# A change to a kernel

A Trainium2 kernel in raw Bass. Each change is traced through the code before it is run; then its result is given, and at the end why.

## The inputs

The reference program's inputs, by name, type and shape:

~~~text
x: float32 [64, 32, 256]
cond_2048: float32 [64, 256]
L0_cond_W_ih: float32 [256, 768]
L0_cond_W_hh: float32 [256, 768]
L0_cond_b_ih: float32 [768]
L0_cond_b_hh: float32 [768]
L0_attn_Wq: float32 [2048, 256]
L0_attn_Wk: float32 [2048, 256]
L0_attn_Wv: float32 [2048, 256]
L0_attn_Wo: float32 [256, 2048]
L0_attn_gq: float32 [128]
L0_attn_gk: float32 [128]
L0_cond2_b: float32 [256]
L0_ffn_w_gate: float32 [1024, 256]
L0_ffn_w_up: float32 [1024, 256]
L0_ffn_w_down: float32 [256, 1024]
L0_ffn_ln_weight: float32 [1024]
L1_cond_W_emb: float32 [256, 512]
L1_cond_b_emb: float32 [512]
L1_cond_g_norm: float32 [256]
L1_cond_W_qkv: float32 [256, 768]
L1_cond_g_q: float32 [16]
L1_cond_g_k: float32 [16]
L1_cond_W_out: float32 [256, 256]
L1_attn_gamma: float32 [256]
L1_attn_Wq: float32 [256, 2048]
L1_attn_Wkv: float32 [256, 256]
L1_attn_Wo: float32 [2048, 256]
L1_ffn_w_fc: float32 [1024, 256]
L1_ffn_w_proj: float32 [256, 1024]
~~~

## The kernel

This version passes the check below. Parts that the changes do not touch are left out, as marked.

~~~python
from contextlib import ExitStack
import numpy as np
import concourse.bass as bass
from concourse import mybir
F32 = mybir.dt.float32
BF16 = mybir.dt.bfloat16
I32 = mybir.dt.int32
ALU = mybir.AluOpType
ACT = mybir.ActivationFunctionType
AX = mybir.AxisListType
P = 128
B, T, D = 64, 32, 256
KD = D // P
H, HD = 16, 128
CD = 16
F = 1024
# ... lines 17 to 22 left out
HU = H // 2
UNITS = 2 * NA
HT = 4
QK_TILES = HU
V_TILES = H * HD // 512
TILES = QK_TILES
PAIRS = GA * HU // HT
HP = HU // PAIRS
BLK = 64
NBLK = 2 * F * D // BLK // P
QMAX = 15
SHRINKS = np.linspace(0.4, 1.0, 16)
NS = len(SHRINKS)
PIECES = 8
PC = NBLK * BLK // PIECES
PB = NBLK // PIECES
GROUP = 4
NG = NS // GROUP
GROUPS = PIECES * NG
# ... lines 42 to 45 left out
class Tally:
    def __init__(self, sem, per_trip):
        self.sem, self.per_trip, self.n = sem, per_trip, 0
    def raised_by(self, ins):
        self.n += 1
        ins.then_inc(self.sem, 1)
        return ins
# ... lines 53 to 57 left out
def layers(nc, io, out):
    with ExitStack() as ctx:
# ... lines 60 to 74 left out
        cols = sb("cols", [P, 18])
        kmask = sb("kmask", [P, 10])
        w_big = sb("w_big", [P, 4, KD * H * HD])
        gru_mem = sb("gru_mem", [P, 2 * H * TA])
        work = sb("work", [P, 13312])
# ... lines 80 to 84 left out
        ffn_mem = sb("ffn_mem", [P, 4 * F])
        gate_q = ffn_mem[:, 0:F].bitcast(BF16).rearrange("p (k n) -> p k n", k=KD)
        up_q = ffn_mem[:, F:2 * F].bitcast(BF16).rearrange("p (k n) -> p k n", k=KD)
        down_q = ffn_mem[:, 2 * F:3 * F].bitcast(BF16).rearrange("p (k n) -> p k n", k=KF)
        ln_row = ffn_mem[:, 3 * F:4 * F]
        fc_t = ffn_mem[:, 0:2 * F].rearrange("p (k n) -> p k n", k=KD)
        proj_t = ffn_mem[:, 2 * F:4 * F].rearrange("p (k n) -> p k n", k=KF)
        v_dram = nc.dram_tensor("value_rows", (B, T, H * HD), F32, kind="Internal").ap()
        v_by_group = v_dram.rearrange("(r b) t n -> (b t) r n", b=GB)
        w5_dram = nc.dram_tensor("w5_dequantised", (P, NBLK * BLK), F32, kind="Internal").ap()
        film = sb("film", [P, 2, KD, B])
        stats = sb("stats", [P, 448])
        psum = ctx.enter_context(nc.psum_tensor("psum", [P, 8, 512], F32))
        def bank(b):
            return psum[:, b, :]
        def bank_bf(b):
            return psum[:, b, :].bitcast(BF16)
        taps = sb("taps", [P, KD, B])[:, :, :]
        mask = trig[:, 0, :]
        cos_q, sin_q = trig[:, 1, :], trig[:, 2, :]
        cos_k, sin_k, cos_k2, sin_k2 = (trig[:, j, :] for j in range(3, 7))
        GK0, B0, BE0, GN0, GM0, WM0 = 0, 2, 4, 8, 10, 12
        carve_at = [0]
        def carve(area, n):
            o = carve_at[0]
            carve_at[0] += n
            return area[:, o:o + n]
        x_steps = carve(gru_mem, KD * T * B).rearrange("p (k n) -> p k n", k=KD)
        w_ih = carve(gru_mem, KD * 3 * D).rearrange("p (k n) -> p k n", k=KD)
        w_hh = carve(gru_mem, KD * 3 * D).rearrange("p (k n) -> p k n", k=KD)
        gates = carve(gru_mem, 2 * P)
        change = carve(gru_mem, P)
        h_rows = carve(gru_mem, 2 * P).rearrange("p (u d) -> p u d", u=2)
        carve_at[0] = 0
        bias_rows = x_res[0:4].rearrange("p g d -> p (g d)")[:, 0:4 * P]
        bias_pick = stats[0:4, 0:P]
        cand = probs_t[:, 0, :]
        w_emb = sb("w_emb", [P, KD * 2 * D])
        raw = gru_mem[:, 4096:6144], gru_mem[:, 6144:8192], work[:, 10752:12800]
        abs_sums = stats[:, 440:443]
        w5 = work[:, 0:NBLK * BLK]
        w5_tmp = [area.rearrange("p (j n) -> p j n", j=GROUP) for area in
                  (work[:, 4096:4096 + GROUP * PC], work[:, 8704:8704 + GROUP * PC], ffn_mem[:, 0:GROUP * PC],
                   work[:, 10752:10752 + GROUP * PC])]
        w5_abs = ffn_mem[:, 2048:2048 + PC], probs_t[:, 1:5, :].rearrange("p e n -> p (e n)")
        late = W5_PARTS[-1][0]
        def w5_piece(q):
            return gru_mem[:, (q - late) * PC:(q - late + 1) * PC] if q >= late else w5[:, q * PC:(q + 1) * PC]
        err = ffn_mem[:, 2560:2560 + NS * PB].rearrange("p (s b) -> p s b", s=NS)
        pick = ffn_mem[:, 2688:2688 + NS * PB].rearrange("p (s b) -> p s b", s=NS)
        bases = ffn_mem[:, 2816:2816 + NBLK * BLK // PC * PB]
        amax, base, inv_base, best_err, best_shr, inv_shr, scale5 = \
            (ffn_mem[:, 2880 + PB * j:2880 + PB * (j + 1)] for j in range(7))
        def blocks(ap):
            return ap.rearrange("p (b e) -> p b e", e=BLK)
        def per_block(ap):
            return ap.unsqueeze(2).broadcast_to([P, PB, BLK])
        v_stage = w_emb[:, 0:2 * 512].rearrange("p (s n) -> p s n", s=2)
        qk_t = work[:, 512:4608].rearrange("p (s h n) -> p s h n", s=2, h=HU)
        v_tok = work[:, 4608:6656].rearrange("p (g n) -> p g n", g=GA)
        sq = work[:, 6656:8704].rearrange("p (u n) -> p u n", u=4)
        att = work[:, 8704:9216].rearrange("p (e j) -> p e j", j=T)
        head_ss = work[:, 9216:9216 + TA]
        p_rows = work[:, 9728:10240]
        att_t = work[:, 10240:10752].rearrange("p (e i) -> p e i", i=T)
        o_t = gru_mem[:, 0:H * TA].rearrange("p (h n) -> p h n", h=H)
        qk_ms = stats[:, 0:32]
        qk_r = stats[:, 32:64]
        row_max = stats[:, 64:80]
        row_sum = stats[:, 80:96]
        x_t = work[:, 10752:11264].rearrange("p (k n) -> p k n", k=KD)
        y_t = work[:, 11264:11776].rearrange("p (k n) -> p k n", k=KD)
        y_tok = work[:, 11776:12288].rearrange("p (g n) -> p g n", g=GA)
        yq = work[:, 12288:12544].bitcast(BF16)
        yq_t = work[:, 12544:12800].bitcast(BF16).rearrange("p (k n) -> p k n", k=KD)
        sil = work[:, 12800:13312]
        def hidden_bufs(area):
            return (area[:, 0:1024], area[:, 1024:2048], area[:, 2048:2560].bitcast(BF16),
                    area[:, 2560:3072].bitcast(BF16).rearrange("p (f n) -> p f n", f=KF), area[:, 3072:4096])
        hid_of = [hidden_bufs(gru_mem[:, 4096:8192]), hidden_bufs(w_big[:, 3, :])]
# ... lines 165 to 177 left out
        xn = work[:, 0:512].rearrange("p (g n) -> p g n", g=GA)
        first_rows = xn
        xn_t = work[:, 512:1024].rearrange("p (k n) -> p k n", k=KD)
        c_qk = work[:, 1024:2048].rearrange("p (g n) -> p g n", g=GA)
        c_sq = work[:, 2048:3072].rearrange("p (g n) -> p g n", g=GA)
        k_blocks = work[:, 3072:5120].rearrange("p (k b h j) -> p k b h j", k=KD, b=GB, h=HU)
        c_v = work[:, 5120:6144].rearrange("p (g h d) -> p g h d", g=GA, h=H)
        c_q_t = work[:, 6144:6656].rearrange("p (g k n) -> p g k n", g=GA, k=KD)
        c_p = work[:, 6656:7168]
        c_o = work[:, 7168:7424].rearrange("p (k n) -> p k n", k=KD)
        c_att = work[:, 7680:8704].rearrange("p (g e j) -> p g e j", g=GA, j=T)
# ... lines 189 to 197 left out
        xl = work[:, 8704:9216].rearrange("p (g n) -> p g n", g=GA)
        xl_t = work[:, 9216:9728].rearrange("p (k n) -> p k n", k=KD)
        k_rot = work[:, 9728:10240].rearrange("p (s n) -> p s n", s=2)
        v1 = sb("v1", [P, GA, HD])
        mask_bf = sb("mask_bf", [P, T], BF16)
        p1_t = work[:, 10496:11520].rearrange("p (g n) -> p g n", g=GA)
        r_att = work[:, 11520:12544].rearrange("p (g e j) -> p g e j", g=GA, j=T)
# ... lines 205 to 207 left out
        x3_buf = work[:, 12544:13056].rearrange("p (g n) -> p g n", g=GA)
# ... lines 209 to 222 left out
        shr_pre, shr_raised, shr_cut, rest_on, sq_on, w5_based, w5_on, shr_err, in_step, out_step = \
            (tally(n, k) for n, k in (("shr_pre", 1), ("shr_raised", NG), ("shr_cut", NG), ("rest_on", NG), ("sq_on", NG),
                                      ("w5_based", 1), ("w5_on", 1), ("shr_err", NG), ("in_step", 4), ("out_step", 10)))
# ... lines 226 to 237 left out
        soft_step, gain_on = tally("soft_step", 7), tally("gain_on", 0)
# ... lines 239 to 278 left out
        def ffn1(c):
            if isinstance(c, int) and c == NA - 1:
                return x_c, *(work[:, j * 512:(j + 1) * 512].rearrange("p (k n) -> p k n", k=KD) for j in range(2))
# ... lines 282 to 298 left out
        def _(sp):
# ... lines 300 to 302 left out
            sp.dma_start(w5[:, 0:PC], io["w5"][:, 0:PC]).then_inc(w5_first_in, 16)
            sp.dma_start(w5[:, PC:], io["w5"][:, PC:]).then_inc(w5_in, 16)
            sp.dma_start(x_steps[:, :, 4 * B:], io["x_steps"][:, :, 4 * B:])\
                .then_inc(steps_in, 16)
            for dst, src in ((trig[:], "trig"), (cols[:, 0:12], "cols"), (ln_row, "ln_row"),
                             (kmask[:], "kmask"), (shrink_tab[:], "shrinks")):
# ... lines 309 to 319 left out
            def store_w5(n):
# ... lines 321 to 324 left out
                sp.dma_start(w5_dram[:, begin * PC:end * PC], gru_mem[:, 0:(end - begin) * PC] if begin == late else
                             w5[:, begin * PC:end * PC]).then_inc(w5_out, 16)
            def load_values(unit, chunk, u):
                sp.dma_start(v_tok, v_by_group[:, bass.ds(chunk * GA, GA), u * HU * HD:(u + 1) * HU * HD])\
# ... lines 329 to 340 left out
            sp.wait_ge(shr_err.sem, GROUPS - 3)
# ... lines 342 to 344 left out
            sp.wait_ge(shr_err.sem, GROUPS)
# ... lines 346 to 362 left out
            def last_chunk(i):
# ... lines 364 to 380 left out
                for n in range(PIECES):
# ... lines 382 to 414 left out
        def _(pe):
# ... lines 416 to 434 left out
            def value_tile(pair, n, parts=range(KD)):
# ... lines 436 to 440 left out
                for k in parts:
                    for j in range(2):
                        mm = pe.matmul(bank(4 + n)[j * B:(j + 1) * B, :], h_all[:, k, :, 2 * pair + j],
                                       w_big[:, 2, k * H * HD + n * 512:k * H * HD + (n + 1) * 512],
# ... lines 445 to 464 left out
            def emb():
# ... lines 466 to 470 left out
                film_sum.raised_by(mm)
            pe.wait_ge(const_in, 16 * 5)
            def qk_tiles(i, u, tiles):
                for n in tiles:
# ... lines 475 to 477 left out
                    for o in range(HP):
                        at = (u * HU + pair * HP + o) * HD
                        for k in range(KD):
                            mm = pe.matmul(bank(n % 2)[:, o * TA:(o + 1) * TA],
                                           w_big[:, s, k * H * HD + at:k * H * HD + at + HD],
# ... lines 483 to 513 left out
            def outputs(unit):
                pe.wait_ge(p_on.sem, unit + 1)
                pe.wait_ge(v_in, 16 * unit + 16)
                for n in range(PAIRS):
# ... lines 518 to 520 left out
                    for h in range(HT):
                        e = half * HT + h
                        mm = pe.matmul(bank(4 + n % 2)[:, h * P:(h + 1) * P], v_tok[:, g, e * HD:(e + 1) * HD],
                                       probs_t[:, g * HU + e, :], start=True, stop=True)
# ... lines 525 to 580 left out
            def chunk(i, tail, ffn):
# ... lines 582 to 624 left out
                if first:
                    pe.wait_ge(raw_sum_on.sem, 3)
                    pe.wait_ge(v_kept.sem, V_TILES * T // 2)
                    raw_sum_all.raised_by(pe.matmul(bank(7)[:, 0:3], ones[:], abs_sums, start=True, stop=True))
# ... lines 629 to 649 left out
            def last_chunk(i):
# ... lines 651 to 688 left out
                residual(i, (0,), range(0, HU))
# ... lines 690 to 693 left out
                residual(i, (1,), range(0, HU))
# ... lines 695 to 700 left out
                residual(i, (0,), range(HU, H))
                gate_up(c, 2)
                residual(i, (1,), range(HU, H))
# ... lines 704 to 721 left out
            def turn_w5(tiles):
                for n in tiles:
# ... lines 724 to 727 left out
                    w5_turned.raised_by(mm)
# ... lines 729 to 746 left out
            def cond_scores(c, g):
                pe.wait_ge(ct_on.sem, GA * c + g + 1)
                for k in range(KD):
                    for b in range(GB):
                        rows = slice(b * T, (b + 1) * T)
                        mm = pe.matmul(bank(cs_bank(g))[rows, k * HU * T:(k + 1) * HU * T].rearrange("p (h j) -> p h j", h=HU),
                                       c_q_t[:, g, k, rows], k_blocks[:, k, b], start=True, stop=True)
                mm.then_inc(cs_sum.sem, 1)
            def cond_outputs(c, g):
                pe.wait_ge(cp_on.sem, GA * c + g + 1)
                for k in range(KD):
                    for s in range(2):
                        for r in range(4):
                            h = HU * k + 2 * r + s
# ... lines 761 to 769 left out
            def q_heads(c, heads):
                for h in heads:
# ... lines 772 to 777 left out
                    for k in range(KD):
                        mm = pe.matmul(bank((h + 2) % 4)[:, 0:TA], wq1[:, k, h * HD:(h + 1) * HD], xl_t[:, k, :],
# ... lines 780 to 838 left out
            def chunk1(i, cond, rot, ffn, prep, late):
# ... lines 840 to 842 left out
                if isinstance(i, int) and i == 1:
                    pe.wait_ge(w5_kept.sem, PIECES)
# ... lines 845 to 854 left out
                if rot:
                    pe.wait_ge(xlt_on.sem, i + 1)
                    for j in range(2):
                        for k in range(KD):
                            mm = pe.matmul(bank(1)[:, j * TA:(j + 1) * TA], w_kv[:, k, j * HD:(j + 1) * HD], xl_t[:, k, :],
# ... lines 860 to 866 left out
                if rot:
                    for g in range(GA):
                        for k in range(KD):
                            mm = pe.matmul(bank(0)[:, g * HD:(g + 1) * HD], xl_t[:, k, g * P:(g + 1) * P],
                                           w_kv[:, k, 2 * HD:3 * HD], start=(k == 0), stop=(k == KD - 1))
# ... lines 872 to 945 left out
                if begun:
                    pe.wait_ge(w5_again, 16 * PIECES)
                    turn_w5(range(PIECES))
# ... lines 949 to 958 left out
            for n in range(QK_TILES):
# ... lines 960 to 984 left out
        def _(act):
# ... lines 986 to 994 left out
            def absolute(q):
                act.wait_ge(w5_based.sem, q + 1)
                if q >= 2:
                    act.wait_ge(rest_on.sem, NG * (q - 1))
                act.activation(w5_abs[q % 2], w5_piece(q), ACT.Abs).then_inc(shr_pre.sem, 1)
            def raised(n, parts):
                q, g = n // NG, n % NG
                if 0 in parts:
                    act.wait_ge(shr_pre.sem, q + 1)
                    if q:
                        act.wait_ge(shr_err.sem, n - NG + 1)
                for j in parts:
                    ins = act.activation(w5_tmp[g][:, j, :], w5_abs[q % 2], ACT.Identity, bias=magic_col[:],
                                         scale=float(1.0 / SHRINKS[g * GROUP + j]))
                if GROUP - 1 in parts:
                    ins.then_inc(shr_raised.sem, 1)
            def squares(n):
                act.wait_ge(rest_on.sem, n + 1)
                act.activation(w5_tmp[n % NG], w5_tmp[n % NG], ACT.Square).then_inc(sq_on.sem, 1)
            for t in range(T):
                u = t - 1
                act.wait_ge(hid_sum.sem, t + 1)
                act.activation(gates, bank(t % 2)[:, RZ], ACT.Tanh, scale=0.5).then_inc(rz_on.sem, 1)
                if t:
                    raised(t, range(0, 1))
                act.wait_ge(cand_in.sem, 2 * t + 2)
                act.activation(cand, cand, ACT.Tanh).then_inc(cand_on.sem, 1)
                if u >= 2:
                    keep_values(u // 2 - 1, u % 2)
                if t:
                    raised(t, range(1, 2))
                act.wait_ge(h_turned.sem, t + 1)
                act.activation(h_all[:, :, :, t], bank(2)[:, t % 2 * P:(t % 2 + 1) * P].rearrange("p (k b) -> p k b", k=KD),
                               ACT.Copy).then_inc(h_kept.sem, 1)
                if t == 0:
                    absolute(0)
                    raised(0, range(0, 2))
                raised(t, range(2, GROUP))
                if t >= 2:
                    squares(t - 2)
                if t % NG == NG - 1 and t < T - 1:
                    absolute(t // NG + 1)
                if t == NG:
# ... lines 1038 to 1046 stand in the diff
                    act.wait_ge(proj_sum.sem, index + 1)
                    if isinstance(unit, int) and unit == 0:
                        if n < 2:
                            act.wait_ge(w5_out, 16 * (n + 1))
                        if n == 1:
                            act.wait_ge(gain_on.sem, 1)
                    else:
                        act.wait_ge(s_sum.sem, unit * PAIRS - PAIRS + pair + 1)
                    dst = qk_t[:, s, pair * HP:(pair + 1) * HP, :].rearrange("p h n -> p (h n)")
                    if s:
                        act.activation(dst, bank(n % 2), ACT.Copy, scale=cols[:, GK0:GK0 + 1])
                    else:
                        act.activation(dst, bank(n % 2), ACT.Copy)
                    if not (isinstance(unit, int) and unit == 0 and pair < 2):
                        act.wait_ge(pick_sum.sem, unit * PAIRS + pair - 1)
                    act.activation(sq[:, pair % 2 * 2 + s, :], bank(n % 2), ACT.Square).then_inc(proj_kept.sem, 1)
            def keep_sums(unit):
                act.wait_ge(pick_sum.sem, unit * PAIRS + PAIRS)
                act.activation(head_ss, bank(2)[:, 0:TA], ACT.Identity, bias=head_eps[:]).then_inc(ss_kept.sem, 1)
            def keep_means(unit):
                act.wait_ge(ss_turned.sem, unit + 1)
                if not (isinstance(unit, int) and unit == 0):
                    act.wait_ge(r_on.sem, unit)
                act.activation(qk_ms.rearrange("p (n h o) -> p n o h", n=2 * GA, o=HP),
                               bank(2)[:, TA:2 * TA].rearrange("p (n o x) -> p n o x", n=2 * GA, o=HP)[:, :, :, 0:PAIRS],
                               ACT.Copy).then_inc(ms_on.sem, 1)
            def take_scores(unit, n):
                act.wait_ge(s_sum.sem, unit * PAIRS + n + 1)
                if not (isinstance(unit, int) and unit == 0) and n == 0:
                    act.wait_ge(at_on.sem, unit)
                by_group = att_t.rearrange("p (g h) i -> p h g i", g=GA)
                for b in range(GB):
                    q = slice(b * T, (b + 1) * T)
                    src = bank(4 + n % 2)[q, :].rearrange("p (o g i) -> p o g i", o=HP, g=GA)[:, :, :, b * T:(b + 1) * T]
                    ins = act.activation(by_group[q, n * HP:(n + 1) * HP], src, ACT.Copy)
# ... lines 1082 to 1095 left out
            def keep_outputs(unit, u, tiles):
                for n in tiles:
                    g, half = n // 2, n % 2
                    act.wait_ge(pv_sum.sem, unit * PAIRS + n + 1)
                    h0 = u * HU + half * HT
# ... lines 1101 to 1129 left out
            def chunk(i, tail, ffn):
# ... lines 1131 to 1133 left out
                keep_qk(2 * i + 1, (0,))
# ... lines 1135 to 1138 left out
                keep_qk(2 * i + 1, (1,))
# ... lines 1140 to 1144 left out
                keep_qk(2 * i + 1, (2,))
# ... lines 1146 to 1148 left out
                keep_qk(2 * i + 1, (3,))
# ... lines 1150 to 1154 left out
                keep_qk(2 * i + 1, (4,))
# ... lines 1156 to 1158 left out
                keep_qk(2 * i + 1, (5, 6))
                if ffn:
                    keep_x1(c)
                keep_qk(2 * i + 1, (7,))
                if first:
                    act.wait_ge(raw_in, 16 * 3)
                    for j, dst in enumerate((gate_q, up_q, down_q)):
                        raw_sum_on.raised_by(act.activation(dst.rearrange("p a b -> p (a b)"), raw[j], ACT.Abs,
# ... lines 1167 to 1172 left out
                for n in range(PAIRS):
                    take_scores(2 * i + 1, n)
                    keep_qk(2 * i + 2, (n,))
                    if n == 0:
                        keep_means(2 * i + 1)
                keep_qk(2 * i + 2, (4,))
                if ffn:
                    keep_y(c)
                keep_qk(2 * i + 2, (5,))
                exps(2 * i + 1)
                keep_qk(2 * i + 2, (6,))
                spread_probs(2 * i + 1)
                keep_qk(2 * i + 2, (7,))
# ... lines 1186 to 1190 left out
            def last_chunk(i):
# ... lines 1192 to 1202 left out
                keep_qk(v, (0, 1))
                hidden_squares(c - 1, 1)
                exps(u)
                keep_qk(v, (2,))
                keep_x1(c)
                keep_qk(v, (3,))
                spread_probs(u)
                keep_hidden(c - 1, 0)
                keep_qk(v, (4, 5))
                keep_hidden(c - 1, 1)
                row_squares(0)
                keep_qk(v, (6, 7))
# ... lines 1215 to 1251 left out
            def keep_w5(tiles):
                for n in tiles:
# ... lines 1254 to 1261 left out
                    w5_kept.raised_by(act.activation(dst, src, ACT.Copy))
# ... lines 1263 to 1279 left out
            def keep_cond_v(c):
                act.wait_ge(cqkv_sum.sem, 3 * c + 3)
                for g in range(GA):
                    by_pair = bank(4)[:, g * D:(g + 1) * D].rearrange("p (h s d) -> p h s d", s=2, d=CD)
                    for s in range(2):
                        ins = act.activation(c_v[:, g, s::2, s * CD:(s + 1) * CD], by_pair[:, :, s, :], ACT.Copy)
                ins.then_inc(cqkv_kept.sem, 1)
            def keep_cond_turned(c, g):
# ... lines 1288 to 1292 left out
                for h in range(HU):
                    ins = act.activation(k_blocks[:, :, :, h, :], src, ACT.Copy, scale=kmask[:, h:h + 1])
# ... lines 1295 to 1342 left out
            def chunk1(i, cond, rot, ffn, prep, late):
# ... lines 1344 to 1346 left out
                if rot:
                    act.wait_ge(xl_turned.sem, i + 1)
                    for k in range(KD):
                        ins = act.activation(xl_t[:, k, :], bank(0)[:, k * TA:(k + 1) * TA], ACT.Copy,
                                             scale=cols[:, GM0 + k:GM0 + k + 1])
# ... lines 1352 to 1360 left out
                if rot:
                    act.wait_ge(kv_sum.sem, 2 * i + 2)
                    act.activation(v1[:].rearrange("p g n -> p (g n)"), bank(0)[:, 0:GA * HD], ACT.Copy).then_inc(v1_on.sem, 1)
# ... lines 1364 to 1378 left out
                if begun:
                    keep_hidden(e, 0)
                if rot:
                    rot_exps(i, 0)
                    rot_exps(i, 1)
                if begun:
                    keep_hidden(e, 1)
                if cond:
                    cond_exps(ci, 0)
                if rot:
                    keep_rot_outputs(i, 0)
                if cond:
                    spread_cond_probs(ci, 0)
                if rot:
                    keep_rot_outputs(i, 1)
                if cond:
                    cond_exps(ci, 1)
                    keep_cond_outputs(ci, 0)
                    spread_cond_probs(ci, 1)
                    keep_cond_outputs(ci, 1)
                if prep:
                    row_squares(i + 2)
                if rot and not cond:
                    keep_x3(i)
                if begun:
                    keep_w5(range(0, 4))
                if ffn:
                    relus(ni, range(0, 4))
                if prep:
                    scale_rows(i + 2)
                if begun:
                    keep_w5(range(4, PIECES))
                if ffn:
                    relus(ni, range(4, KF))
                if cond:
# ... lines 1414 to 1420 stand in the diff
            keep_values(T // 2 - 1, 1)
            chunk(0, False, False)
            chunk(1, False, True)
            with act.Fori(0, NA - 3) as last:
                chunk(last + 2, True, True)
            last_chunk(NA - 1)
            chunk1(0, True, True, False, True, False)
            chunk1(1, True, True, True, True, False)
            with act.Fori(0, NA - 4) as last:
                chunk1(last + 2, True, True, True, True, True)
            chunk1(NA - 2, True, True, True, False, True)
            chunk1(NA - 1, False, True, True, False, True)
            chunk1(NA, False, False, True, False, False)
        @block.gpsimd
        def _(pool):
            const_on.raised_by(pool.memset(ones[:], 1.0))
            const_on.raised_by(pool.memset(minus_half[:], -0.5))
            const_on.raised_by(pool.memset(magic_col[:], MAGIC))
            const_on.raised_by(pool.memset(rms_eps[:], 1e-6))
            const_on.raised_by(pool.memset(head_eps[:], 1e-5))
            const_on.raised_by(pool.memset(picks[:], 0.0))
            pool.wait_ge(const_on.sem, 6)
            const_on.raised_by(pool.memset(picks[:, PAIRS - 1:PAIRS], 1.0 / HD))
            def times_base(q):
                pool.wait_ge(in_step.sem, in_step.at(q + 1, 0))
                pool.tensor_tensor(blocks(w5_piece(q)), blocks(w5[:, q * PC:(q + 1) * PC]), per_block(inv_base), ALU.mult)\
                    .then_inc(w5_based.sem, 1)
            def times_scale(q):
                piece = w5_piece(q)
                pool.wait_ge(out_step.sem, out_step.at(q + 1, 0))
                pool.tensor_tensor(blocks(piece), blocks(piece), per_block(scale5), ALU.mult).then_inc(w5_on.sem, 1)
            for q in range(3):
                times_base(q)
            for q in range(3, PIECES):
                times_scale(q - 3)
                if q >= late:
                    pool.wait_ge(hid_sum.sem, (q - late + 1) * PC // B + 1)
                times_base(q)
            for q in range(PIECES - 3, PIECES - 1):
                times_scale(q)
            def head_rms(unit):
# ... lines 1462 to 1464 left out
                pool.tensor_tensor(qk_r, qk_ms, minus_half[:, 0:2 * GA * HU], ALU.pow).then_inc(r_on.sem, 1)
# ... lines 1466 to 1504 left out
            pool.wait_ge(rest_on.sem, GROUPS)
            pool.wait_ge(h_on.sem, T)
            pool.memset(probs_t[:], 0.0).then_inc(pads_on.sem, 1)
            times_scale(PIECES - 1)
# ... lines 1509 to 1518 left out
            pads_on.raised_by(pool.memset(c_v, 0.0))
# ... lines 1520 to 1531 left out
        def _(dve):
            def link(ins, step=prep_step, trip=0, fill=None):
                step.raised_by(ins)
                if fill is not None:
                    next(fill, None)
                dve.wait_ge(step.sem, step.at(trip, step.n))
# ... lines 1538 to 1563 left out
            def piece_in(q):
                def slink(ins):
                    link(ins, in_step, q)
                if q:
                    dve.wait_ge(w5_based.sem, q)
                slink(dve.tensor_reduce(amax, blocks(w5[:, q * PC:(q + 1) * PC]), AX.X, ALU.max, apply_absolute_value=True))
                in_step.raised_by(dve.tensor_scalar(bases[:, q * PB:(q + 1) * PB], amax, 1e-8, 1.0 / QMAX, ALU.max, ALU.mult))
# ... lines 1571 to 1573 left out
            def piece_out(q, part):
                def slink(ins):
                    link(ins, out_step, q)
                piece = w5_piece(q)
                if part == 0:
                    dve.wait_ge(shr_err.sem, NG * q + NG)
                    slink(dve.tensor_tensor(err, err, shrinks_sq.unsqueeze(2).broadcast_to([P, NS, PB]), ALU.mult))
                    slink(dve.tensor_reduce(best_err, err.rearrange("p s b -> p b s"), AX.X, ALU.min))
                elif part == 1:
                    slink(dve.tensor_tensor(pick, err, best_err.unsqueeze(1).broadcast_to([P, NS, PB]), ALU.is_gt))
                    slink(dve.scalar_tensor_tensor(pick, pick, 2.0, shrinks.unsqueeze(2).broadcast_to([P, NS, PB]),
                                                   ALU.mult, ALU.add))
                elif part == 2:
                    slink(dve.tensor_reduce(best_shr, pick.rearrange("p s b -> p b s"), AX.X, ALU.min))
                    slink(dve.reciprocal(inv_shr, best_shr))
                    if q:
                        dve.wait_ge(w5_on.sem, q)
                    slink(dve.tensor_tensor(scale5, best_shr, bases[:, q * PB:(q + 1) * PB], ALU.mult))
                elif part == 3:
                    slink(dve.tensor_tensor(blocks(piece), blocks(piece), per_block(inv_shr), ALU.mult))
                else:
                    slink(dve.tensor_scalar(piece, piece, float(QMAX), -float(QMAX), ALU.min, ALU.max))
                    slink(dve.tensor_scalar(piece, piece, MAGIC, MAGIC, ALU.add, ALU.subtract))
                    out_step.end_trip()
            def errors(n):
                g = n % NG
                dve.wait_ge(sq_on.sem, n + 1)
                dve.tensor_reduce(err[:, g * GROUP:(g + 1) * GROUP, :].rearrange("p s b -> p (s b)"),
                                  blocks(w5_tmp[g].rearrange("p j n -> p (j n)")), AX.X, ALU.add).then_inc(shr_err.sem, 1)
            def round_off(n):
                q, g = n // NG, n % NG
                dve.wait_ge(shr_raised.sem, n + 1)
                dve.tensor_scalar(w5_tmp[g], w5_tmp[g], MAGIC + QMAX, MAGIC, ALU.min, ALU.subtract).then_inc(shr_cut.sem, 1)
                dve.wait_ge(shr_cut.sem, n + 1)
                for j in range(GROUP):
                    tmp = w5_tmp[g][:, j, :]
                    ins = dve.scalar_tensor_tensor(tmp, w5_abs[q % 2], -float(1.0 / SHRINKS[g * GROUP + j]), tmp,
                                                   ALU.mult, ALU.add)
                ins.then_inc(rest_on.sem, 1)
            for t in range(T):
                u = t % 2
                q = t // NG
                if t == 0:
                    dve.wait_ge(w5_first_in, 16)
                    piece_in(0)
                dve.wait_ge(rz_on.sem, t + 1)
                dve.scalar_tensor_tensor(cand, gates[:, 0:P], 1.0, bank(u)[:, HN], ALU.add, ALU.mult)\
                    .then_inc(cand_in.sem, 1)
                dve.wait_ge(cand_in.sem, 2 * t + 1)
                dve.scalar_tensor_tensor(cand, cand, 0.5, bank(u)[:, IN], ALU.mult, ALU.add)\
                    .then_inc(cand_in.sem, 1)
                if t % NG == 3 and q >= 1:
                    piece_out(q - 1, 1)
                elif t % NG == 0 and q >= 2:
                    piece_out(q - 2, 3)
                dve.wait_ge(cand_on.sem, t + 1)
                dve.tensor_tensor(change, h_rows[:, u, :], cand, ALU.subtract).then_inc(carry_on.sem, 1)
                dve.wait_ge(carry_on.sem, 2 * t + 1)
# ... lines 1632 to 1654 stand in the diff
                dve.wait_ge(film_sum.sem, 1)
                for m in range(4):
                    src = bank(6)[:, m * B:(m + 1) * B]
                    if m < KD:
                        link(dve.tensor_scalar(film[:, 0, m, :], src, cols[:, BE0 + m:BE0 + m + 1], 1.0, ALU.add, ALU.add))
# ... lines 1660 to 1669 stand in the diff
                link(dve.reciprocal(cols[:, WM0 + 3:WM0 + 6], cols[:, WM0:WM0 + 3]))
                for j, dst in enumerate((gate_q, up_q, down_q)):
                    link(dve.tensor_scalar(raw[j], raw[j], cols[:, WM0 + 3 + j:WM0 + 4 + j], MAGIC, ALU.mult, ALU.add))
                    link(dve.tensor_scalar(raw[j], raw[j], MAGIC, 1.0, ALU.subtract, ALU.min))
                    ternary_on.raised_by(dve.tensor_scalar(dst.rearrange("p a b -> p (a b)"), raw[j], -1.0, None, ALU.max))
            def head_rms(unit):
                dve.wait_ge(ms_on.sem, unit + 1)
                rsqrt(link, qk_r, qk_ms, stats[:, 96:128])
            def soft_in(unit):
                def ulink(ins):
                    link(ins, soft_step, unit)
                dve.wait_ge(s_on.sem, unit * PAIRS + PAIRS)
                if isinstance(unit, int) and unit == UNITS - 1:
                    head_rms(unit)
                else:
                    dve.wait_ge(r_on.sem, unit + 1)
                q_r, k_r = (qk_r.rearrange("p (g s h) -> p g s h", g=GA, s=2)[:, :, s, :].unsqueeze(3)
                            .broadcast_to([P, GA, HU, T]) for s in range(2))
                by_group, by_group_t = (ap.rearrange("p (g h) j -> p g h j", g=GA) for ap in (att, att_t))
                ulink(dve.tensor_tensor(by_group_t, by_group_t, k_r, ALU.mult))
                dve.transpose(att.rearrange("p e j -> p (e j)"), att_t.rearrange("p e i -> p (e i)")).then_inc(at_on.sem, 1)
                dve.wait_ge(at_on.sem, unit + 1)
                ulink(dve.tensor_tensor(by_group, by_group, q_r, ALU.mult))
                ulink(dve.tensor_tensor(att, att, mask.unsqueeze(1).broadcast_to([P, H, T]), ALU.add))
                ulink(dve.tensor_reduce(row_max, att, AX.X, ALU.max))
                dve.tensor_tensor(att, att, per_row(row_max, T), ALU.subtract).then_inc(z_on.sem, 1)
            def soft_out(unit):
                def ulink(ins):
                    link(ins, soft_step, unit)
                dve.wait_ge(e_on.sem, unit + 1)
                ulink(dve.tensor_reduce(row_sum, att, AX.X, ALU.add))
                ulink(dve.reciprocal(row_sum, row_sum))
                ulink(dve.tensor_tensor(att, att, per_row(row_sum, T), ALU.mult))
                soft_step.end_trip()
                if not (isinstance(unit, int) and unit == 0):
                    dve.wait_ge(p_on.sem, unit)
                dve.transpose(p_rows, att.rearrange("p e j -> p (e j)")).then_inc(pt_on.sem, 1)
            def quantise_y(c, flink):
# ... lines 1708 to 1712 left out
                dve.tensor_scalar(gate_a, y_max, 1.0 / INT8, cols[:, WM0:WM0 + 1], ALU.mult, ALU.mult)
                dve.tensor_scalar(up_a, y_max, 1.0 / INT8, cols[:, WM0 + 1:WM0 + 2], ALU.mult, ALU.mult)
# ... lines 1715 to 1736 left out
            def quantise_hidden(c, g, flink):
# ... lines 1738 to 1746 left out
                dve.tensor_scalar(h_as[g], h_max, 1.0 / INT8, cols[:, WM0 + 2:WM0 + 3], ALU.mult, ALU.mult)
# ... lines 1748 to 1760 left out
            def chunk(i, tail, ffn):
                c = i - 1
                first = isinstance(i, int) and i == 0
                def flink(ins):
                    link(ins, ffn_step, c)
                def tail_link(ins):
                    link(ins, hid_step, c - 1)
# ... lines 1768 to 1785 left out
                if ffn:
# ... lines 1787 to 1791 left out
                    conv(c, range(T), x_t, y_t, xt_on, 1, conv_on, cols[:, B0:B0 + KD])
# ... lines 1793 to 1797 left out
            def last_chunk(i):
                c = i - 1
                u, v = 2 * i, 2 * i + 1
                def flink(ins):
                    link(ins, ffn_step, c)
                def tail_link(ins):
                    link(ins, hid_step, c - 1)
                def hlink(ins):
                    link(ins, hid_step, c)
                def clink(ins):
                    link(ins, c_step, 0)
                def conv1(lags):
                    conv(c, lags, x_t, y_t, xt_on, 1, conv_on, cols[:, B0:B0 + KD])
# ... lines 1811 to 1841 left out
                w_out_on.raised_by(ins)
# ... lines 1843 to 1866 left out
                film_rows(1, lambda ins: link(ins, c_step, 1))
                conv_last(range(18, T))
            def conv_last(lags):
                conv(NA - 1, lags, x_t, y_t, xt_on, 1, conv_on, cols[:, B0:B0 + KD])
# ... lines 1871 to 1885 left out
            def cond_rms(c, clink):
                for g in range(GA):
                    dve.wait_ge(csq_on.sem, GA * c + g + 1)
                    dve.tensor_reduce(c_ms[:, 32 * g:32 * g + 32], c_sq[:, g, :].rearrange("p (e d) -> p e d", d=CD),
                                      AX.X, ALU.add).then_inc(css_on.sem, 1)
                dve.wait_ge(css_on.sem, GA * c + GA)
                clink(dve.tensor_scalar(c_ms, c_ms, 1.0 / CD, 1e-6, ALU.mult, ALU.add))
                rsqrt(clink, c_r, c_ms, c_tmp)
            def cond_norm(c, g, clink):
                part = c_qk[:, g, :].rearrange("p (e d) -> p e d", d=CD)
                dve.tensor_tensor(part, part, per_row(c_r[:, 32 * g:32 * g + 32], CD), ALU.mult).then_inc(cqn_on.sem, 1)
# ... lines 1897 to 1961 left out
            def chunk1(i, cond, rot, ffn, prep, late):
                ci, ni = i + 1, i - 1
                def clink(ins):
                    link(ins, c_step, ci)
                def rlink(ins):
                    link(ins, r_step, i)
# ... lines 1968 to 1973 left out
                def elink(ins):
                    link(ins, hid_step, e)
# ... lines 1976 to 1981 left out
                if begun:
                    quantise_y(e, lambda ins: link(ins, ffn_step, e))
# ... lines 1984 to 1986 left out
                if cond:
                    cond_rms(ci, lambda ins: link(ins, c_step, ci, heads))
# ... lines 1989 to 2013 left out
                    cond_soft_in(ci, 0, clink)
                if rot:
                    rot_soft_out(i, 1, rlink)
                if cond:
                    cond_soft_out(ci, 0, clink)
                if begun:
                    add_ffn(e, 1)
                if late:
                    dve.wait_ge(res_on.sem, ni)
                    dve.wait_ge(pj_sum.sem, ni)
                    dve.tensor_tensor(y_buf.rearrange("p g n -> p (g n)"), bank(6),
                                      y_buf.rearrange("p g n -> p (g n)"), ALU.add).then_inc(y_on.sem, 1)
                if cond:
                    cond_soft_in(ci, 1, clink)
                conv2(range(4, 10))
                if cond:
                    cond_soft_out(ci, 1, clink)
                conv2(range(10, T))
                if cond:
                    layer_norm(ci, clink)
                    c_step.end_trip()
                if prep:
                    film_rows(i + 2, lambda ins: link(ins, c_step, i + 2))
                if rot and not cond:
                    add_attention1(i)
                    conv(i, range(T), *ffn1(i)[1:], xt2_on, 1, conv2_on, None)
                if ffn and not cond:
                    dve.wait_ge(y_out, 16 * ni + 16)
                    dve.wait_ge(pj_sum.sem, ni + 1)
                    dve.tensor_tensor(y_buf.rearrange("p g n -> p (g n)"), bank(6),
                                      ffn1(ni)[0].rearrange("p g n -> p (g n)"), ALU.add).then_inc(y_on.sem, 1)
                if rot and cond:
                    if ffn:
                        dve.wait_ge(res_on.sem, ni + 1)
# ... lines 2048 to 2055 stand in the diff
                piece_out(PIECES - 1, part)
            chunk(0, False, False)
            chunk(1, False, True)
            chunk(2, True, True)
            with dve.Fori(0, NA - 4) as last:
                chunk(last + 3, True, True)
            last_chunk(NA - 1)
            chunk1(0, True, True, False, True, False)
            chunk1(1, True, True, True, True, False)
            with dve.Fori(0, NA - 4) as last:
                chunk1(last + 2, True, True, True, True, True)
            chunk1(NA - 2, True, True, True, False, True)
            chunk1(NA - 1, False, True, True, False, True)
            chunk1(NA, False, False, True, False, False)
def trig_tables():
    inv = (1.0 / np.float32(10000.0) ** (np.arange(0, HD, 2, dtype=np.float32) / np.float32(HD))).astype(np.float32)
    angle = np.concatenate([inv, inv])[:, None] * np.arange(T, dtype=np.float32)[None, :]
    cos, sin = np.cos(angle).astype(np.float32), np.sin(angle).astype(np.float32)
    sign = np.where(np.arange(HD) < HD // 2, -1.0, 1.0).astype(np.float32)[:, None]
    scale = np.float32(HD ** -0.5)
    mask = np.where(np.arange(T)[None, :] > (np.arange(P) % T)[:, None], np.float32(NEG), np.float32(0))
    return np.ascontiguousarray(np.stack(
        [mask, cos, sin, cos * scale, sin * sign * scale, -cos * sign * scale, sin * scale], 1).astype(np.float32))
def host_layouts(inp):
    a = {k: np.asarray(v) for k, v in inp.items()}
    x, cond = a["x"], a["cond_2048"]
    def rows(w):
        return np.ascontiguousarray(w.reshape(-1, P, w.shape[1]).transpose(1, 0, 2))
    def flat(w):
        return np.ascontiguousarray(w.reshape(P, -1))
    def col(v):
        return v.reshape(-1, P).T
    def every(v):
        return np.ascontiguousarray(np.broadcast_to(v, (P,) + v.shape))
    wk = a["L1_attn_Wkv"][:, :HD]
# ... lines 2091 to 2095 left out
    return {
# ... lines 2097 to 2107 left out
        "cols": np.ascontiguousarray(np.concatenate(
            [col(a["L0_attn_gq"]), col(a["L0_attn_gk"]), col(a["L0_cond2_b"]), col(a["L1_cond_b_emb"]),
             col(a["L1_cond_g_norm"]), col(a["L1_attn_gamma"])], 1)),
        "kmask": np.concatenate([np.repeat(np.eye(HU, dtype=np.float32), CD, 0), np.tile(a["L1_cond_g_q"], HU)[:, None],
                                 np.tile(a["L1_cond_g_k"], HU)[:, None]], 1),
# ... lines 2113 to 2126 left out
        "W_kv": rows(np.concatenate([wk, np.roll(wk, HD // 2, 1), a["L1_attn_Wkv"][:, HD:]], 1)),
# ... lines 2128 to 2138 left out
~~~

## The check

Each version is built for the chip and then run in the instruction-level simulator with its race detector on. The run must end, and the outputs must be finite and agree with the reference within bounds. A version can fail by a data race, a semaphore race, a deadlock, NaN or inf, wrong values, a read of memory that it has not written, or a refusal by the build. The simulator fills memory that was never written with NaN and refuses most reads of bytes that still belong to an earlier tile.

## Change 1, to the kernel above

~~~diff
--- before.py
+++ after.py
@@ -1038,9 +1038,7 @@
                     act.wait_ge(const_in, 16 * 5)
                     act.activation(mask_bf[:], mask, ACT.Copy)
                     const_on.raised_by(act.activation(ident_bf[:], ident[:], ACT.Copy))
-            squares(GROUPS - 2)
             keep_values(T // 2 - 2, 1)
-            squares(GROUPS - 1)
             def keep_qk(unit, tiles):
                 for n in tiles:
                     index, s, pair = unit * TILES + n, n % 2, n // 2
@@ -1414,7 +1412,11 @@
                     apply_norm(ci)
                 if ffn and cond:
                     keep_residual(ni)
-            keep_qk(0, range(QK_TILES))
+            keep_qk(0, range(0, 2))
+            squares(GROUPS - 2)
+            keep_qk(0, range(2, 4))
+            squares(GROUPS - 1)
+            keep_qk(0, range(4, QK_TILES))
             keep_values(T // 2 - 1, 0)
             act.wait_ge(shr_err.sem, GROUPS)
             keep_sums(0)
@@ -1632,23 +1634,28 @@
                 dve.scalar_tensor_tensor(change, gates[:, P:2 * P], 1.0, change, ALU.add, ALU.mult).then_inc(carry_on.sem, 1)
                 dve.wait_ge(carry_on.sem, 2 * t + 2)
                 dve.scalar_tensor_tensor(h_rows[:, 1 - u, :], change, 0.5, cand, ALU.mult, ALU.add).then_inc(h_on.sem, 1)
-                if t >= 3:
+                if 3 <= t < T - 1:
                     errors(t - 3)
                 if t:
                     round_off(t - 1)
                 if t == 0:
                     dve.wait_ge(w5_in, 16)
                     dve.wait_ge(const_in, 16 * 5)
+                    gain_on.raised_by(dve.tensor_scalar(cols[:, GK0:GK0 + 1], cols[:, GK0:GK0 + 1], cols[:, GK0 + 1:GK0 + 2],
+                                                        HD ** -0.5, ALU.mult, ALU.mult))
+                    link(dve.tensor_scalar(kmask[:, 0:HU], kmask[:, 0:HU], kmask[:, 8:9], kmask[:, 9:10], ALU.mult, ALU.mult))
+                    link(dve.tensor_scalar(kmask[:, 0:HU], kmask[:, 0:HU], CD ** -0.5, None, ALU.mult))
                 if t % NG == 0 and q >= 2:
                     piece_out(q - 2, 4)
                 if t % NG == 1 and q < PIECES - 1:
                     piece_in(q + 1)
                 if t % NG == 2 and q >= 1:
                     piece_out(q - 1, 0)
-                if t % NG == 3 and q >= 1:
+                if t % NG == 3 and 1 <= q < PIECES - 1:
                     piece_out(q - 1, 2)
+            round_off(GROUPS - 1)
+            errors(GROUPS - 4)
             errors(GROUPS - 3)
-            round_off(GROUPS - 1)
             dve.wait_ge(h_kept.sem, T)
             dve.wait_ge(h_on.sem, T)
             def films():
@@ -1660,10 +1667,6 @@
                         dve.tensor_scalar(film[:, 0, m, :], film[:, 0, m, :], cols[:, GN0 + m:GN0 + m + 1], None, ALU.mult)
                     else:
                         dve.tensor_scalar(film[:, 1, m - KD, :], src, cols[:, BE0 + m:BE0 + m + 1], None, ALU.add)
-            gain_on.raised_by(dve.tensor_scalar(cols[:, GK0:GK0 + 1], cols[:, GK0:GK0 + 1], cols[:, GK0 + 1:GK0 + 2],
-                                                HD ** -0.5, ALU.mult, ALU.mult))
-            link(dve.tensor_scalar(kmask[:, 0:HU], kmask[:, 0:HU], kmask[:, 8:9], kmask[:, 9:10], ALU.mult, ALU.mult))
-            link(dve.tensor_scalar(kmask[:, 0:HU], kmask[:, 0:HU], CD ** -0.5, None, ALU.mult))
             def ternary():
                 dve.wait_ge(raw_sum_all.sem, 1)
                 link(dve.tensor_scalar(cols[:, WM0:WM0 + 3], bank(7)[:, 0:3], 1.0 / (F * D), 1e-5, ALU.mult, ALU.max))
@@ -2048,8 +2051,8 @@
                     add_attention1(i)
                 if rot:
                     r_step.end_trip()
-            piece_out(PIECES - 2, 3)
-            piece_out(PIECES - 2, 4)
+            for part in range(2, 5):
+                piece_out(PIECES - 2, part)
             errors(GROUPS - 2)
             errors(GROUPS - 1)
             for part in range(5):
~~~

### Trace

1. Hunks in order.
 - Activation queue, after the recurrence: `squares(GROUPS - 2)` and `squares(GROUPS - 1)` leave their place before `keep_qk`. They touch w5_tmp[2], w5_tmp[3], `rest_on`, `sq_on`.
 - Activation queue, main sequence: `keep_qk(0, ...)` is split 0-1, 2-3, 4-7 with the two squares between. It touches qk_t, sq, banks 0-1, `proj_sum`, `w5_out`, `gain_on`.
 - Vector loop: `errors(28)` leaves t = 31; the gain and kmask instructions enter t = 0; `piece_out(6, 2)` leaves t = 31; after the loop the order becomes round_off(31), errors(28), errors(29).
 - Vector, after `films`: the old gain and kmask instructions go.
 - Vector tail: `piece_out(6, part)` for parts 2, 3, 4.

2. Sizes. NBLK = 2·1024·256/64/128 = 64, so w5 is 4096 columns, PC = 512, PB = 8, NG = 4, GROUPS = 32. From P = GB·T, GB = 4. qk_t holds 4096 columns over 2·8 heads, so TA = 256, GA = 2, PAIRS = 4, HP = 2. Scratch groups: w5_tmp[0] = work[4096:6144], w5_tmp[1] = work[8704:10752], w5_tmp[2] = ffn_mem[0:2048], w5_tmp[3] = work[10752:12800].

3. Gain and kmask at t = 0. Are the inputs loaded? `dve.wait_ge(const_in, 16 * 5)` stands directly before, and exactly five loads, cols and kmask among them, are listed for it. The Trainium skill (DMA page) states that only the full 16 per transfer means the data landed; 80 is the full count. The two kmask instructions each use `link`, so the second reads finished bytes. The fp32 [P,1] operands are the same legal ones as before. `gain_on` still has one increment. The values are right.

4. `piece_out(6)`. At t = 30 part 0 runs, at t = 31 part 1, then parts 2, 3, 4 in the tail. Increments of `out_step`: 2 + 2 + 3 + 1 + 2 = 10 = its per-trip count. Does another trip come between? piece 5 ended at t = 28 with part 4, and piece 7 begins after the tail. Part 2 reads `pick`, `best_shr` and `bases`. Could errors(28) or errors(29) spoil them? They write err[:, 0:8], ffn_mem from 2560 and within 2560:2688; pick starts at 2688. Part 1 consumed err and its `slink` waited. This closes.

5. Error order on Vector. errors(28) needs `sq_on` 29; Activation issues squares(28) at t = 30. errors(29) needs 30, given by squares(29) at t = 31. squares(29) needs `rest_on` 30, given by round_off(29) at t = 30. No cycle here. The increments of `shr_err` still come as 28, 29, 30, 31, so the sync queue's `shr_err` ≥ 29 still means errors(28) is done.

6. Does the split of keep_qk deadlock? squares(30) now waits behind tiles 0 and 1. Those need `proj_sum` 1 and 2, `w5_out` 16 and 32, and `gain_on` 1, now early. Tiles 2 and 3 have pair = 1 and skip `pick_sum`. errors(30) needs sq_on 31. The Vector tail ahead of it needs `w5_on` 6, from the Pool's times_scale(5), fed by piece 5 at t = 28. None of these printed waits needs errors(30). The calls of `store_w5` on the sync queue are left out; one of the first two stores issued after `sp.wait_ge(shr_err.sem, GROUPS)` would make a cycle, but no printed line shows that.

7. Buffers of the delayed squares. squares(30) writes ffn_mem[0:2048] and squares(31) writes work[10752:12800]. Tiles 0-3 write qk_t within work[512:3584] and sq within work[6656:8704]. No overlap.

8. Tiles 4-7. Destinations: tile 4 is work[1536:2048], tile 5 is work[3584:4096], tile 6 is work[2048:2560], tile 7 (s = 1, pair 3) is 2560 + 3·512 = work[4096:4608]. That last range is the first 512 columns of w5_tmp[0]. The last group using slot 0 is n = 28. Its last reader is errors(28), on Vector: `dve.tensor_reduce(err[...], blocks(w5_tmp[g]...)...)`.

9. What orders errors(28) before tile 7's write on Activation? In the old code squares(31) waited `rest_on` 32, raised by round_off(31), which came after errors(28) and errors(29) on Vector. Tile 1 also waited `gain_on` 1, raised after both as well. Vector is strict FIFO per the Trainium skill's PSUM page, so either edge covered the read.

10. The same edges in the new code. `rest_on` 32 comes from `round_off(GROUPS - 1)`, now ahead of errors(28). `gain_on` 1 comes from t = 0, 31 steps earlier. Both of these edges are gone.

11. Is there another edge? Tile 7's printed waits are `proj_sum` 8 and `pick_sum` ≥ 2, both from TensorE. The recurrence gives TensorE h_on 32, which Vector raises before round_off(31). The wait `act.wait_ge(shr_err.sem, GROUPS)` stands after all of keep_qk, too late. `sq_on` goes the wrong way: errors(28) waits for Activation, and nothing returns.

12. Could `w5_out` 32 supply the edge? It would if the second stored part held piece 6, since piece_out(6, 2) follows errors(29) on Vector. W5_PARTS is left out. The Pool wait `(q - late + 1) * PC // B + 1` allows late = 5, 6 or 7: for q = 7 these give 25, 17 and 9. With late = 5 or 6 the second part ends at piece 4 or 5, finished at t = 24 or 28, before errors(28). Late = 7 would save it. Tile 1 writes work[2560:3072], the place of w5 piece 5, which fits a late of 5 or 6, where the projection need not wait for the last pieces. This cannot be settled from the printed lines.

13. Other memory behind the lost edges. Slot 1, work[8704:10752], overlaps att and head_ss. `keep_sums(0)` writes head_ss only after `shr_err` 32, so that one holds. v_tok overlaps slot 0 above 4608 and its load belongs behind `shr_err` 29. The Pool's memset of probs_t waits `rest_on` 32 and `h_on` 32; errors(28) does not read probs_t. Only tile 7 is exposed.

14. Weighing. Numerically nothing changes if Vector runs promptly: errors(28) comes right after round_off(31), while tile 7 comes several projections later. Wrong values are therefore unlikely. But errors(28) reading work[4096:4608] and keep_qk tile 7 writing it are on two engines with no printed wait between them, and the race detector judges ordering. The alternatives are an unseen TensorE wait or late = 7, either of which would restore the order, and a deadlock through an unseen sync-queue placement. The forecast is a data race on the first 512 columns of w5_tmp[0].

Verdict before the run: it fails with a data race (chance of passing: 27 in 100).

### Result

The version failed with a data race.

~~~text
RaceCondition: Single-core race (core 0)
WRITE(work) without proper synchronization with prior op READ(work) which is DVE instruction #448, but this WRITE is only synchronized with DVE instructions through #447.
Prior Instruction I-7417 : DVE TensorReduce wait:S[sq_on]>=29 out=[dt.float32@ffn_mem_set+2560:[[4096, 128], [1, 32]]] in=[dt.float32@work_set+4096:[[13312, 128], [64, 32], [1, 64]]] op=AluOpType.add axis=AxisListType.X  update:S[shr_err]++1
Current Instruction I-4768 : ACT Activation wait:S[proj_sum]>=8 out=[dt.float32@work_set+4096:[[13312, 128], [1, 512]]] in=[dt.float32@psum_set+512:[[4096, 128], [1, 512]], 0, dt.float32@cols_set:[[18, 128], [1, 1]], 0] func=ActivationFunctionType.Copy 
~~~

## Trying a fix

Steps 8 to 11 found this. TensorReduce I-7417, DVE #448, is `errors(28)` reading from work+4096; I-4768, waiting `proj_sum` ≥ 8, is tile 7's 512-column copy there. DVE order is known only through #447. The activation queue needs `shr_err` ≥ 29 before it.

~~~diff
--- before.py
+++ after.py
@@ -1417,4 +1417,5 @@
             keep_qk(0, range(2, 4))
             squares(GROUPS - 1)
+            act.wait_ge(shr_err.sem, GROUPS - 3)
             keep_qk(0, range(4, QK_TILES))
             keep_values(T // 2 - 1, 0)
~~~

`shr_err` reaches 29 only when errors(28) completes, so tile 7's write is ordered after the read. No cycle arises: errors(28) needs squares(28) and round_off(31) needs the raises of t = 31, all issued earlier on the activation queue. Later `shr_err` increments come from the same vector queue, after the counted ones. No buffer or count changes. A second race behind the lost `gain_on` and `rest_on` edges, in left-out lines, is the remaining risk. Chance of passing: 84 in 100.

The patched version passed the check.

The run confirms that waiting for `shr_err` 29 orders tile 7's write after the read, and that neither a deadlock nor a second race follows; the patched version was not run on a chip. The patch cures the fault and keeps every hunk of the change. It stands before tile 4, so tiles 4 to 6 also give up their overlap with `errors(28)`; a wait directly before tile 7's copy is another place, which was not run.

## Why change 1 failed

The rule, from the message, is that a write must be ordered after a prior read of its bytes; when the read is on another engine, some wait must cover it, directly or through a chain. Before the change, `squares(GROUPS - 1)` stood ahead of `keep_qk`, and its wait for `rest_on` 32, like tile 1's for `gain_on`, covered `errors(28)` by queue order on Vector.

On a chip the order is equally absent. By the skill's rates, the reduce takes about 2.3 µs, while ACT first has `squares(31)` and six 512-column activations, about 5 µs (not run). Corruption is therefore unlikely but nothing forbids it.

The trace in hindsight. Steps 8 to 10 decided it, and they hold. The first run settles step 12's doubt: `w5_out` 32 supplied no edge that covered the read, so the case that would have saved tile 7 does not hold. It also settles step 14's doubt about an unseen TensorE wait, and no deadlock came before the race. The patched version's pass shows that step 6's cycle through the sync queue does not arise there either, and that the check finds no second fault behind the first. Step 12 rested on the left-out `W5_PARTS`, step 6 on the left-out sync-queue calls of the stores, and step 13 on the unprinted place of the `v_tok` load.

To carry over. When instructions are reordered or a semaphore's increment is moved earlier, list each older read or write that its waits covered by queue order, and check every later access that conflicts with it for a remaining edge, down to partial overlaps such as one tile's 512 columns.
